# A change to a kernel

A Trainium2 kernel in raw Bass. Each change is traced through the code before it is run; then its result is given, and at the end why.

## The inputs

From the reference program:

~~~python
kernel_name = 'mk_xattn_ffn_d2_seqx_r8_4cc5ed'
~~~

The reference program's inputs, by name, type and shape:

~~~text
x: float32 [32, 128, 128]
ctx_1024: float32 [32, 128, 128]
mask_BxSxS2_ik1: int32 [32, 128, 128]
L0_xattn_Wq: float32 [128, 128]
L0_xattn_Wk: float32 [128, 128]
L0_xattn_Wv: float32 [128, 128]
L0_xattn_Wo: float32 [128, 128]
L0_ffn_W1: float32 [512, 128]
L0_ffn_b1: float32 [512]
L0_ffn_W2: float32 [128, 512]
L0_ffn_b2: float32 [128]
L1_xattn_Wq: float32 [128, 128]
L1_xattn_bq: float32 [128]
L1_xattn_Wk: float32 [32, 128]
L1_xattn_bk: float32 [32]
L1_xattn_Wv: float32 [32, 128]
L1_xattn_bv: float32 [32]
L1_xattn_Wo: float32 [128, 128]
L1_xattn_bo: float32 [128]
L1_xattn_ln_g: float32 [128]
L1_xattn_ln_b: float32 [128]
L1_ffn_wg_red: float32 [16, 128]
L1_ffn_wg: float32 [8, 16]
L1_ffn_w1: float32 [8, 128, 512]
L1_ffn_b1: float32 [8, 512]
L1_ffn_w2: float32 [8, 512, 128]
L1_ffn_b2: float32 [8, 128]
~~~

## The kernel

This version passes the check below. Parts that the changes do not touch are left out, as marked.

~~~python
from contextlib import ExitStack
import numpy as np
import concourse.bass as bass
from concourse import mybir
ALU = mybir.AluOpType
ACT = mybir.ActivationFunctionType
AX = mybir.AxisListType
F32 = mybir.dt.float32
BF16 = mybir.dt.bfloat16
F16 = mybir.dt.float16
I32 = mybir.dt.int32
B, S, D = 32, 128, 128
HEADS, DK = 16, 8
# ... lines 14 to 16 left out
EXPERTS, GATE = 8, 16
QUARTERS = 4
HQ = HEADS // QUARTERS
PAIR = 2 * S
PAIRS = B // 2
BODY = 6
# ... lines 23 to 25 left out
NB = (B - AHEAD) // BODY
QSLOT = (0, 0, 1, 0, 1, 2)
KSLOT = (0, 1, 0, 2, 1, 0)
SLOTS = len(QSLOT)
# ... lines 30 to 36 stand in the diff
RW = 2 * D + 4
SCORE_AT, TOKEN_AT = 2 * D, 2 * D + 1
TOKENS = B * S
# ... lines 40 to 44 left out
def build(nc, a, out):
    ctx = ExitStack()
    with ctx:
        def sb(name, shape, dt=F32):
            return ctx.enter_context(nc.sbuf_tensor(name, shape, dt))
        sems = {}
        def sem(name):
            if name not in sems:
                sems[name] = ctx.enter_context(nc.semaphore(name))
            return sems[name]
        def count(value):
            return max(value, 0) if isinstance(value, int) else value
        bank = [ctx.enter_context(nc.psum_tensor(f"bank{i}", [128, 512], F32)) for i in range(8)]
        SCORE = bank[0:2]
        SCORET = bank[2:4]
# ... lines 60 to 65 stand in the diff
        X = XR[:, :, D:2 * D]
        eye = sb("eye", [128, 128])
        eyeb = sb("eyeb", [128, 128], BF16)
# ... lines 69 to 93 left out
        mask = sb("mask", [128, BODY, 128], BF16)
# ... lines 95 to 102 left out
        rotB = [sb(f"rotB{i}", [128, PAIR]) for i in range(2)]
        full = [sb(f"full{i}", [128, PAIR]) for i in range(2)]
        rest = [sb(f"rest{i}", [128, PAIR]) for i in range(2)]
# ... lines 106 to 122 stand in the diff
        omv = sb("omv", [128, 2])
        orstd = sb("orstd", [128, 1])
        oln = sb("oln", [128, 128])
# ... lines 126 to 134 left out
        def carve(tile, *widths):
            flat = tile[:].rearrange("p h s -> p (h s)").bitcast(F32)
            ends_ = np.cumsum(widths)
# ... lines 138 to 175 left out
        before = sb("before", [128, 128], BF16)
        onesb = sb("onesb", [128, 128], BF16)
        rows_d = nc.dram_tensor("expert_rows", [(EXPERTS + 1) * REGION, RW], F32, kind="Internal").ap()
        xd = a["x"].rearrange("b s d -> s b d")
        maskd = a["mask"].rearrange("b q k -> q b k")
# ... lines 181 to 186 stand in the diff
            (F1[:], a["F1"]), (F2[:], a["F2"].rearrange("(c p) n -> p c n", p=128)), (wgr[:], a["wg"]),
            (eyeb[:], a["eyeb"]), (negI[:], a["negI"]), (upper[:], a["upper"]),
# ... lines 189 to 228 left out
        def is_batch(t):
            return not isinstance(t, int) or 0 <= t < B
        def is_pair(p):
            return not isinstance(p, int) or 0 <= p < PAIRS
        def pair(k):
            return body["i"] * (BODY // 2) + k // 2
# ... lines 235 to 251 left out
        def _(sp):
# ... lines 253 to 258 left out
            def attention(L):
                T0, P0 = L * B, L * PAIRS
                n_kv = (HEADS, KV1)[L]
# ... lines 262 to 356 left out
        def _(pe):
            pe.wait_ge(sem("first_loaded"), FIRST_LOADED)
            def quantize_sums():
                for i in range(2):
                    pe.wait_ge(sem("abs_summed"), count(i + 1))
                    nc.tensor.matmul(bank[i][:, 0:1], ones[:], qred[:, i:i + 1], start=True, stop=True).then_inc(sem("abs_total"), 1)
                pe.wait_ge(sem("gate_unit"), count(5))
                nc.tensor.transpose(bank[2][0:GATE, 0:EXPERTS], wgs[:, 1, :], eye[0:EXPERTS, 0:EXPERTS]).then_inc(sem("gate_T"), 1)
                pe.wait_ge(sem("quantized"), 2)
                pe.wait_ge(sem("gate_unitT"), 1)
            def attention(L):
# ... lines 368 to 380 stand in the diff
                def project_q(k, half):
                    p = pair(k)
                    if is_pair(p) and half <= 1 - L:
                        if half == 0:
                            pe.wait_ge(sem("xnT_ready"), p + P0 + 1)
                            if L == 0:
                                pe.wait_ge(sem("k_rotated"), count(2 * p))
                            else:
                                pe.wait_ge(sem("k_full"), p + P0)
                        mm = nc.tensor.matmul(QK[:, half * PAIR:(half + 1) * PAIR], W0[:, 1, :] if half else WQ, xnT[:],
                                              start=True, stop=True)
                        if half == 1 - L:
                            mm.then_inc(sem("q_projected"), 1)
                def project_k(k, half):
                    p, b = pair(k), turn(k)
                    if is_pair(p) and half <= 1 - L:
                        if half == 0:
# ... lines 398 to 400 left out
                            else:
                                pe.wait_ge(sem("q_full"), p + P0 + 1)
                        mm = nc.tensor.matmul(QK[0:m, half * PAIR:(half + 1) * PAIR], W0[:, 3, :] if half else WK, ctxT[b][:],
# ... lines 404 to 415 stand in the diff
                            if L:
                                mm = nc.tensor.matmul(o, ones[0:1, :], rowsb[0:1, 0, 0:m], start=False, stop=True)
                        mm.then_inc(sem("v_projected"), 1)
                def scores(t, c, k):
                    if not is_batch(t):
                        return
                    pb, tb = turn(k), k % 2
                    if c == 0:
                        pe.wait_ge(sem(f"q_stacked{L}{pb}"), 16 * SLOTS * turns(k))
                        pe.wait_ge(sem(f"k_stacked{L}{pb}"), 16 * SLOTS * turns(k))
                        if L:
                            pe.wait_ge(sem("mask_made"), pair(k) + 1)
                    pe.wait_ge(sem("maxima"), count(4 * (t + T0) + c - 1))
                    o = SCORE[c % 2]
                    if L:
                        nc.tensor.matmul(o[:].rearrange("p (h k) -> p h k", h=HQ), negI[:],
                                         mask[:, k % BODY, :].unsqueeze(1).broadcast_to([128, HQ, 128]),
                                         start=True, stop=False, skip_group_check=True)
                    for i in range(HQ):
                        h = c * HQ + i
                        kv = h if L == 0 else c
                        mm = nc.tensor.matmul(o[:, i * 128:(i + 1) * 128], Qs[pb][0:TERMS, h, tb * S:(tb + 1) * S],
                                              Ks[pb][0:TERMS, kv, tb * S:(tb + 1) * S],
                                              start=(L == 0), stop=True, skip_group_check=bool(L))
                    mm.then_inc(sem("scores_ready"), 1)
                def scoresT(t, c, k):
                    if not is_batch(t):
                        return
# ... lines 444 to 450 stand in the diff
                                         negI[:].unsqueeze(1).broadcast_to([128, HQ, 128]),
                                         start=True, stop=False, skip_group_check=True)
                        mm = nc.tensor.matmul(o[:].rearrange("p (h q) -> p h q", h=HQ), Ks[pb][0:ROWS, c, tb * S:(tb + 1) * S],
                                              Qs[pb][0:ROWS, c * HQ:(c + 1) * HQ, tb * S:(tb + 1) * S],
                                              start=False, stop=True, skip_group_check=True)
                    else:
                        for i in range(HQ):
                            h = c * HQ + i
# ... lines 459 to 482 stand in the diff
                        pe.wait_ge(sem("negmax_split"), 4 * (t + T0) + 4)
                        pe.wait_ge(sem("negmaxT_ready"), count(t + T0))
                        nc.tensor.transpose(MAXT, negp[:].rearrange("p c h -> p (c h)"),
                                            eyeb[:]).then_inc(sem("negmax_transposed"), 1)
                def out_transpose(t):
                    if is_batch(t):
                        if L == 0:
                            pe.wait_ge(sem("out_norm0"), 2 * t + 2)
                        else:
                            pe.wait_ge(sem("out_centred"), t + 1)
                        pe.wait_ge(sem("outT_ready"), count(t + T0))
                        nc.tensor.transpose(OUTT, (onorm if L == 0 else oln)[:], eye[:]).then_inc(sem("out_transposed"), 1)
                def out_project(t):
                    if is_batch(t):
                        if is_batch(t + 3):
                            pe.wait_ge(sem("negmaxT_ready"), t + T0 + 4)
                        pe.wait_ge(sem("outT_ready"), t + T0 + 1)
                        mm = nc.tensor.matmul(OUTP, oT[:], WO, start=True, stop=(L == 0))
                        if L:
                            mm = nc.tensor.matmul(OUTP, ones[0:1, :], rowsb[0:1, 1, :], start=False, stop=True)
                        mm.then_inc(sem("out_projected"), 1)
                def project(j, half):
                    if j % 2 == 0:
                        project_q(j + 6, half)
                    else:
# ... lines 508 to 533 stand in the diff
                    if is_pair(p):
                        pe.wait_ge(sem("f_xn_ready"), 2 * p + 2)
                        pe.wait_ge(sem("f_xnT_ready"), count(p - 1))
                        for h in range(2):
                            mm = nc.tensor.transpose(bank[b][:, h * S:(h + 1) * S], fxn[:, b, h, :], eye[:])
                        mm.then_inc(sem("f_transposed"), 1)
                def up(p, b):
                    if is_pair(p):
                        pe.wait_ge(sem("f_xnT_ready"), p + 1)
                        for c in range(FC):
                            if c % 2 == 0:
                                pe.wait_ge(sem("f_relu"), count(FC * (p - 1) + c + 2))
                            mm = nc.tensor.matmul(bank[2 + c // 2][:, c % 2 * PAIR:(c % 2 + 1) * PAIR], F1[:, c * 128:(c + 1) * 128],
                                                  fxnT[:, b, :], start=True, stop=True)
                            if c % 2 == 1:
                                mm.then_inc(sem("f_up"), 1)
                def down(p, b):
                    pe.wait_ge(sem("f_relu"), FC * (p + 1))
                    for h in range(2):
                        pe.wait_ge(sem("f_added"), count(2 * p + h - 1))
                        for c in range(FC):
                            mm = nc.tensor.matmul(bank[(4, 7)[h]][:, 0:128], hT[:, b, c, h * S:(h + 1) * S], F2[:, c, :],
                                                  start=(c == 0), stop=(c == FC - 1))
                        mm.then_inc(sem("f_down"), 1)
# ... lines 558 to 567 left out
                pe.wait_ge(sem("f_added"), 2 * PAIRS)
            def gate():
                G = B // 4
                def transposes(g):
# ... lines 572 to 574 left out
                    for h in range(4):
                        mm = nc.tensor.transpose(bank[g % 2][:, h * S:(h + 1) * S], XR[:, 4 * g + h, 0:D], eye[:])
                    mm.then_inc(sem("m_transposed"), 1)
# ... lines 578 to 582 left out
                def logits(g):
                    pe.wait_ge(sem("m_reduced_read"), g + 1)
                    pe.wait_ge(sem("logits_centred"), count(g - 1))
                    for h in range(4):
                        mm = nc.tensor.matmul(bank[4 + g % 2][:, h * EXPERTS:(h + 1) * EXPERTS],
                                              xrT[g % 2][:, h * S:(h + 1) * S], wgT[:], start=True, stop=True)
                    mm.then_inc(sem("m_logits"), 1)
                def ranks(g):
# ... lines 591 to 594 left out
                    mm = nc.tensor.matmul(o, before[:], ch.rearrange("p t e -> p (t e)"), start=True, stop=False, skip_group_check=True)
                    for i in range(3):
                        mm = nc.tensor.matmul(o[:, (i + 1) * EXPERTS:].rearrange("p (t e) -> p t e", e=EXPERTS), onesb[:],
                                              ch[:, i:i + 1, :].broadcast_to([128, 3 - i, EXPERTS]),
                                              start=False, stop=(g == 0 and i == 2), skip_group_check=True)
                    if g:
                        pe.wait_ge(sem("summed"), g)
                        mm = nc.tensor.matmul(o.rearrange("p (t e) -> p t e", e=EXPERTS), onesb[:],
# ... lines 603 to 617 left out
            def experts():
                def step(j, r, turn):
# ... lines 620 to 624 left out
                    if not isinstance(j, int) or 0 <= j + 1 < BLOCKS:
# ... lines 626 to 628 left out
                        for c in range(FC):
                            mm = nc.tensor.matmul(bank[1 + n1][:, c * 128:(c + 1) * 128], W1e[n1][:, c * 128:(c + 1) * 128], bxT[n1],
                                                  start=True, stop=True)
                        mm.then_inc(sem("b_up"), 1)
                    if not isinstance(j, int) or 0 <= j < BLOCKS:
# ... lines 634 to 638 left out
                        for c in range(FC):
                            mm = nc.tensor.matmul(bank[4 + r][:, 0:D], bhT[r][:, c * 128:(c + 1) * 128],
# ... lines 641 to 657 left out
        def _(act):
            act.wait_ge(sem("ones_set"), 1)
            nc.scalar.activation(warm[:], ones[:, 0:1], ACT.Exp).then_inc(sem("warm"), 1)
            def attention(L):
                T0, P0 = L * B, L * PAIRS
                def evac_xnT(k):
                    p = pair(k)
                    if is_pair(p):
                        act.wait_ge(sem("xn_transposed"), p + P0 + 1)
                        act.wait_ge(sem("q_projected"), count(p + P0))
                        nc.scalar.copy(xnT[:], XNT).then_inc(sem("xnT_ready"), 1)
                def whole(k, which):
                    p = pair(k)
                    if is_pair(p):
                        m = (128, KV1 * DK)[which]
                        nm = "qk"[which]
                        act.wait_ge(sem(f"{nm}_projected"), p + P0 + 1)
                        act.wait_ge(sem(f"{nm}_pieces"), count(3 * (p + P0)))
                        nc.scalar.activation(full[which][0:m, :], QK[0:m, 0:PAIR], ACT.Identity, bias=cols[0:m, which:which + 1]
                                             ).then_inc(sem(f"{nm}_full"), 1)
                def high(k, which):
                    p = pair(k)
                    if is_pair(p):
                        m = 128 if L == 0 or which == 0 else KV1 * DK
                        nm = "qk"[which]
                        act.wait_ge(sem(f"{nm}_full"), p + P0 + 1)
                        act.wait_ge(sem(f"{nm}_stacked{L}{turn(k - 2)}"), count(16 * SLOTS * turns(k - 2)))
                        nc.scalar.copy(piece[which][0:m, 0, :], full[which][0:m, :]).then_inc(sem(f"{nm}_high"), 1)
                def values(k):
                    p = pair(k)
                    if is_pair(p):
                        n_kv = (HEADS, KV1)[L]
# ... lines 690 to 706 stand in the diff
                        if is_batch(t - 3):
                            act.wait_ge(sem("out_transposed"), (t + T0) - 2)
                        act.wait_ge(sem(f"max_rows{L}{k % 2}"), count(16 * pair(k)))
                        nc.scalar.copy(negpT[k % 2][:], MAXT[0:3 * HEADS, :]).then_inc(sem("negmaxT_ready"), 1)
                def evac_out(t):
                    if is_batch(t):
                        act.wait_ge(sem("out_transposed"), t + T0 + 1)
                        act.wait_ge(sem("out_projected"), count(t + T0))
                        if L == 0:
                            nc.scalar.copy(oT[:], OUTT).then_inc(sem("outT_ready"), 1)
                        else:
                            nc.scalar.activation(oT[:], OUTT, ACT.Identity, bias=cols[:, 3:4], scale=cols[:, 2:3]
                                                 ).then_inc(sem("outT_ready"), 1)
                def normalise(k):
                    p = pair(k)
                    if is_pair(p):
                        act.wait_ge(sem("shifted"), 2 * (p + P0) + 2)
                        act.wait_ge(sem("xn_transposed"), count(p + P0))
                        for i in range(2):
                            x = X[:, 2 * p + i, :] if isinstance(p, int) else X[:, bass.ds(p * 2 + i, 1), :].rearrange("p o d -> p (o d)")
                            nc.scalar.activation(xn[:, i, :], x, ACT.Identity, bias=shift[:, i:i + 1], scale=rstd[:, i:i + 1]
# ... lines 728 to 733 stand in the diff
                        high(j + 5, 0)
                        normalise(j + 7)
# ... lines 736 to 750 left out
            def ffn(early):
                def evac_xnT(p, b):
                    if is_pair(p):
                        act.wait_ge(sem("f_transposed"), p + 1)
                        act.wait_ge(sem("f_up"), count(2 * (p - 1)))
                        nc.scalar.copy(fxnT[:, b, :], bank[b][:, 0:PAIR]).then_inc(sem("f_xnT_ready"), 1)
# ... lines 757 to 819 left out
        def _(pool):
# ... lines 821 to 829 left out
            def rstd_of(name, index, n, mv_, rs_, depth=1):
                pool.wait_ge(sem(name + "_stats"), count(2 * n * (index + 1)))
                pool.wait_ge(sem(name), count(n * (index + 1 - depth)))
                nc.gpsimd.tensor_tensor(rs_, mv_[:, :, 1:2].rearrange("p n o -> p (n o)"), powers[:, 5:5 + n], ALU.add).then_inc(sem(name + "_rstd"), 1)
                pool.wait_ge(sem(name + "_rstd"), 2 * index + 1)
                nc.gpsimd.tensor_tensor(rs_, rs_, powers[:, 0:n], ALU.pow).then_inc(sem(name + "_rstd"), 1)
            def attention(L):
                T0, P0 = L * B, L * PAIRS
                def whole(k, which):
                    p = pair(k)
                    if is_pair(p):
                        nm = "qk"[which]
                        pool.wait_ge(sem(f"{nm}_rotated"), 2 * p + 2)
                        pool.wait_ge(sem(f"{nm}_pieces"), count(3 * (p + P0)))
                        nc.gpsimd.tensor_tensor(full[which][:], rotA[which][:], rotB[which][:], ALU.add).then_inc(sem(f"{nm}_full"), 1)
                def cut(k, which):
                    p = pair(k)
                    if is_pair(p):
                        nm = "qk"[which]
                        m = 128 if L == 0 or which == 0 else KV1 * DK
                        h, f, r, pc = (piece[which][0:m, 0, :], full[which][0:m, :], rest[which][0:m, :], piece[which])
                        pool.wait_ge(sem(f"{nm}_high"), p + P0 + 1)
                        nc.gpsimd.tensor_tensor(pc[0:m, 1, :], f, h, ALU.subtract).then_inc(sem(f"{nm}_pieces"), 1)
# ... lines 853 to 863 stand in the diff
                        pool.wait_ge(sem("out_centred"), count(t))
                        nc.gpsimd.tensor_tensor(orstd[:], omv[:, 1:2], powers[:, 5:6], ALU.add).then_inc(sem("out_rstd"), 1)
                        pool.wait_ge(sem("out_rstd"), 2 * t + 1)
                        nc.gpsimd.tensor_tensor(orstd[:], orstd[:], powers[:, 0:1], ALU.pow).then_inc(sem("out_rstd"), 1)
                def shift_of(p):
                    pool.wait_ge(sem("xn_ready_rstd"), 2 * (p + P0) + 2)
                    nc.gpsimd.tensor_tensor(shift[:], mv[:, :, 0], rstd[:], ALU.mult).then_inc(sem("shifted"), 1)
                    pool.wait_ge(sem("shifted"), 2 * (p + P0) + 1)
                    nc.gpsimd.tensor_tensor(shift[:], zero[:, 0:2], shift[:], ALU.subtract).then_inc(sem("shifted"), 1)
                def step(t, j):
                    k, which = (j + 4, 1) if j % 2 == 0 else (j + 5, 0)
                    if L == 0:
# ... lines 876 to 888 stand in the diff
            for i in range(3):
                nc.gpsimd.memset(Qs[i][0:TERMS], 0.0).then_inc(sem("stacks_cleared"), 1)
# ... lines 891 to 896 left out
            def ffn_rstd(p, b):
                if is_pair(p):
                    rstd_of("f_xn_ready", p, 2, fmv[:, b], frstd[:, b], 2)
            def ffn_bias(p):
                if is_pair(p):
                    pool.wait_ge(sem("f_xn_ready"), 2 * p + 2)
                    x = X[:, 2 * p:2 * p + 2, :] if isinstance(p, int) else X[:, bass.ds(p * 2, 2), :]
                    nc.gpsimd.tensor_tensor(x, x, rowsb[:, 2:3, :].broadcast_to([128, 2, 128]), ALU.add).then_inc(sem("f_biased"), 1)
# ... lines 905 to 916 left out
            nc.gpsimd.tensor_tensor(mrstd[:], mmv[:, :, 1], powers[:, 5:6].broadcast_to([128, B]), ALU.add).then_inc(sem("m_rstd"), 1)
# ... lines 918 to 942 left out
        def _(dve):
            nc.vector.memset(ones[:], 1.0).then_inc(sem("ones_set"), 1)
            nc.vector.memset(XR[:, :, SCORE_AT:RW], 0.0).then_inc(sem("tails_cleared"), 1)
# ... lines 946 to 953 stand in the diff
            def norm_stats(name, index, n, src, st_, mv_):
                for i in range(n):
                    nc.vector.bn_stats(st_[:, i, :], src(i)).then_inc(sem(name + "_stats"), 1)
# ... lines 957 to 960 left out
            def norm_apply(name, index, n, src, mv_, rs_, dst):
                dve.wait_ge(sem(name + "_rstd"), count(2 * (index + 1)))
                for i in range(n):
                    nc.vector.tensor_scalar(dst(i), src(i), mv_[:, i, 0:1], rs_[:, i:i + 1], ALU.subtract, ALU.mult
                                            ).then_inc(sem(name), 1)
            def attention(L):
                T0, P0 = L * B, L * PAIRS
                n_kv = (HEADS, KV1)[L]
                NORM = (2, 4)[L]
# ... lines 970 to 973 left out
                def x_stats(k):
                    p = pair(k)
                    if is_pair(p):
                        dve.wait_ge(sem("xn_ready"), count(2 * (p + P0)))
                        norm_stats("xn_ready", p + P0, 2, x_of(p), stats, mv)
                def rotate(k, which):
                    p = pair(k)
                    if not is_pair(p):
                        return
                    nm = "qk"[which]
                    dve.wait_ge(sem(f"{nm}_projected"), p + P0 + 1)
                    dve.wait_ge(sem(f"{nm}_full"), count(p + P0))
                    for tab, dst, off in ((cosT, rotA, 0), (sinT, rotB, PAIR)):
                        ins = nc.vector.tensor_tensor(
                            dst[which][:].rearrange("p (b s) -> p b s", b=2),
# ... lines 989 to 1009 stand in the diff
                        return
                    dve.wait_ge(sem(f"adj_loaded{turn(k)}"), 16 * turns(k))
                    dve.wait_ge(sem("scoresT_ready"), count(8 * (p + P0) - 16))
                    for i in range(2):
                        ins = nc.vector.scalar_tensor_tensor(mask[:, (k + i) % BODY, :], adj[turn(k)][:, i, :], 0.0, upper[:],
                                                             ALU.is_equal, ALU.max)
                    ins.then_inc(sem("mask_made"), 1)
                def maxima(t, c, k):
                    if is_batch(t):
                        dve.wait_ge(sem("scores_ready"), 4 * (t + T0) + c + 1)
                        nc.vector.tensor_reduce(negmax[:, k % 2, c * HQ:(c + 1) * HQ], SCORE[c % 2][:].rearrange("p (h k) -> p h k", h=HQ),
                                                AX.X, ALU.max, negate=True).then_inc(sem("maxima"), 1)
                def split_max_high(t, k):
                    if is_batch(t):
                        dve.wait_ge(sem("maxima"), 4 * (t + T0) + 4)
                        dve.wait_ge(sem("negmax_transposed"), count(t + T0))
                        nc.vector.tensor_copy(negp[:, 0, :], negmax[:, k % 2, :]).then_inc(sem("negmax_split"), 1)
                def split_max_rest(t, k):
                    if is_batch(t):
                        dve.wait_ge(sem("negmax_split"), 4 * (t + T0) + 1)
                        nm = negmax[:, k % 2, :]
                        nc.vector.tensor_tensor(negrest[:], nm, negp[:, 0, :], ALU.subtract).then_inc(sem("negmax_split"), 1)
# ... lines 1032 to 1052 stand in the diff
                        dve.wait_ge(sem(f"out_norm{L}"), NORM * t + 2)
                        nc.vector.bn_stats(ostat[:], onorm[:]).then_inc(sem(f"out_norm{L}"), 1)
                        dve.wait_ge(sem(f"out_norm{L}"), NORM * t + 3)
                        dve.sem_inc(sem("stats_seen"), 1)
                        nc.vector.bn_aggr(omv[:], ostat[:]).then_inc(sem(f"out_norm{L}"), 1)
                def centre_out(t):
                    if is_batch(t):
                        dve.wait_ge(sem("out_rstd"), 2 * t + 2)
# ... lines 1061 to 1071 stand in the diff
                        x = X[:, t, :] if isinstance(t, int) else X[:, bass.ds(t, 1), :].rearrange("p o d -> p (o d)")
                        nc.vector.tensor_tensor(x, x, OUTP, ALU.add).then_inc(sem("attn_added"), 1)
                def tile_stats(t):
                    if is_batch(t):
                        dve.wait_ge(sem("attn_added"), t + T0 + 1)
                        x = X[:, t, :] if isinstance(t, int) else X[:, bass.ds(t, 1), :].rearrange("p o d -> p (o d)")
                        st = mstats[:, t, :] if isinstance(t, int) else mstats[:, bass.ds(t, 1), :].rearrange("p o d -> p (o d)")
                        nc.vector.bn_stats(st, x).then_inc(sem("m_stats"), 1)
                def step(t, j):
                    split_max_high(t + 1, j + 1)
                    add_out(t - 3)
                    split_max_rest(t + 1, j + 1)
                    maxima(t + 2, 0, j + 2)
                    if L:
# ... lines 1086 to 1107 stand in the diff
                        out_stats(t - 1)
                return step
            def ffn(early):
                def x_of(p):
                    if isinstance(p, int):
                        return lambda i: X[:, 2 * p + i, :]
                    return lambda i: X[:, bass.ds(p * 2 + i, 1), :].rearrange("p o d -> p (o d)")
                def stats_of(p, b):
                    if is_pair(p):
                        norm_stats("f_xn_ready", p, 2, x_of(p), fstats[:, b], fmv[:, b])
                def normalise(p, b):
                    if is_pair(p):
                        dve.wait_ge(sem("f_transposed"), count(p - 1))
                        norm_apply("f_xn_ready", p, 2, x_of(p), fmv[:, b], frstd[:, b], lambda i: fxn[:, b, i, :])
                def add(p):
                    dve.wait_ge(sem("f_biased"), p + 1)
                    for h in range(2):
                        dve.wait_ge(sem("f_down"), 2 * p + h + 1)
                        x = x_of(p)(h)
                        nc.vector.tensor_tensor(x, x, bank[(4, 7)[h]][:, 0:128], ALU.add).then_inc(sem("f_added"), 1)
# ... lines 1128 to 1138 left out
                dve.wait_ge(sem("f_added"), 2 * PAIRS)
            def gate():
# ... lines 1141 to 1150 left out
                def choose(g):
                    tiles = slice(4 * g, 4 * g + 4)
                    src = bank[4 + g % 2][:, 0:4 * EXPERTS].rearrange("p (h e) -> p h e", h=4)
# ... lines 1154 to 1311 left out
def kernel(**inputs):
# ... lines 1313 to 1326 left out
    arrays = {
        "x": g["x"], "ctxT": g["ctx_1024"].reshape(B * S, D).T, "mask": g["mask_BxSxS2_ik1"],
        "W0": np.stack([wq[order].T, wq[swap].T, wk[order].T, wk[swap].T, g["L0_xattn_Wv"].T, g["L0_xattn_Wo"].T]),
        "cosT": cosT, "sinT": sinT, "eye": np.eye(128, dtype=np.float32),
        "eyeb": np.eye(128).astype(ml_dtypes.bfloat16),
        "negI": (np.eye(128) * MASKED).astype(ml_dtypes.bfloat16),
        "upper": np.triu(np.ones((128, 128)), 1).astype(ml_dtypes.bfloat16),
        "W1Q": g["L1_xattn_Wq"][order].T, "W1K": g["L1_xattn_Wk"][order1].T, "W1V": g["L1_xattn_Wv"].T, "W1O": g["L1_xattn_Wo"].T,
        "cols": cols, "bv": g["L1_xattn_bv"], "bo": g["L1_xattn_bo"], "b2": g["L0_ffn_b2"],
        "F1": g["L0_ffn_W1"].T, "F1b": g["L0_ffn_b1"].reshape(FC, 128).T, "F2": g["L0_ffn_W2"].T,
        "WG": g["L1_ffn_wg_red"].T, "wg": g["L1_ffn_wg"],
        "rank": (EXPERTS - np.arange(EXPERTS)).astype(np.float32),
        "M1": g["L1_ffn_w1"], "M1b": g["L1_ffn_b1"].reshape(EXPERTS, FC, 128).transpose(2, 0, 1), "M2": g["L1_ffn_w2"], "M2b": g["L1_ffn_b2"],
    }
    blanks = (DUMMIES + EXPERTS) * 128
    tails = np.zeros((blanks, RW - 2 * D), np.float32)
    tails[:, TOKEN_AT - 2 * D] = (TOKENS + np.arange(blanks, dtype=np.int32)).view(np.float32)
# ... lines 1344 to 1349 stand in the diff
    for name, v in arrays.items():
        v = np.ascontiguousarray(v)
# ... lines 1352 to 1356 left out
    return r.results[0]["out_0"][0:TOKENS].reshape(B, S, D)
~~~

## The check

Each version is built for the chip and then run in the instruction-level simulator with its race detector on. The run must end, and the outputs must be finite and agree with the reference within bounds. A version can fail by a data race, a semaphore race, a deadlock, NaN or inf, wrong values, a read of memory that it has not written, or a refusal by the build. The simulator fills memory that was never written with NaN and refuses most reads of bytes that still belong to an earlier tile.

## Change 1, to the kernel above

~~~diff
--- before.py
+++ after.py
@@ -30,7 +30,9 @@
 TERMS = 96
 ROWS = TERMS + 3
 VW = DK + 1
-VP = 3 * VW
+VCOL = 32
+GROUPS = 4
+PACKED = GROUPS * VW
 SCALE = float(1.0 / np.sqrt(np.float32(DK)))
 MASKED = -float(2.0 ** 100)
 LN_EPS = 1e-5
@@ -60,6 +62,7 @@
         PVOUT = bank[4]
         MAXT = bank[7][:, 256:320].bitcast(BF16)
         XNT, VAL = bank[5][:, 0:PAIR], bank[5][:, PAIR:2 * PAIR]
+        HEADED = bank[5][:, 0:QUARTERS * PACKED]
         QK = bank[6]
         OUTT, OUTP = bank[7][:, 0:128], bank[7][:, 128:256]
         XR = sb("XR", [128, B, RW])
@@ -106,17 +109,14 @@
         piece = [sb(f"piece{i}", [128, 3, PAIR], BF16) for i in range(2)]
         Qs = [sb(f"Qs{i}", [128, HEADS, PAIR], BF16) for i in range(3)]
         Ks = [sb(f"Ks{i}", [128, HEADS, PAIR], BF16) for i in range(3)]
-        vfull = sb("vfull", [128, 2, 128])
-        vrest = sb("vrest", [128, 2, 128])
-        Vp = sb("Vp", [128, BODY, HEADS, 3, VW], BF16)
+        Vc = sb("Vc", [128, BODY, HEADS, VCOL])
+        gather = sb("gather", [128, PACKED])
         negmax = sb("negmax", [128, 2, HEADS])
         negrest = sb("negrest", [128, HEADS])
         negp = sb("negp", [128, 8, HEADS], BF16)
         negpT = [sb(f"negpT{i}", [3 * HEADS, 128], BF16) for i in range(2)]
         P32 = sb("P32", [128, QUARTERS, 512])
-        Ph = sb("Ph", [128, QUARTERS, 512], F16)
-        Pl = sb("Pl", [128, QUARTERS, 512], F16)
-        osum = sb("osum", [128, HEADS, VW])
+        outs = sb("outs", [128, QUARTERS, 128])
         rden = sb("rden", [128, HEADS])
         onorm = sb("onorm", [128, 128])
         ostat = sb("ostat", [128, 6])
@@ -181,6 +181,7 @@
         ctxd = a["ctxT"]
         first_loads = [
             (eye[:], a["eye"]), (W0[:], a["W0"].rearrange("n e m -> e n m")), (cosT[:], a["cosT"]), (sinT[:], a["sinT"]),
+            (gather[:], a["gather"]),
         ]
         first_loads += [(Ks[i][TERMS:ROWS], a["ones"]) for i in range(3)]
         other_loads = [
@@ -368,13 +369,15 @@
                 T0, P0 = L * B, L * PAIRS
                 n_kv = (HEADS, KV1)[L]
                 m = n_kv * DK
+                NORM = (2, 4)[L]
                 WQ, WK, WV, WO = ((W0[:, 0, :], W0[:, 2, :], W0[:, 4, :], W0[:, 5, :]) if L == 0 else
                                   (W1Q[:], W1K[:], W1V[:], W1O[:]))
-                def xn_transposes(k):
+                def xn_transposes(k, t):
                     p = pair(k)
                     if is_pair(p):
                         pe.wait_ge(sem("xn_ready"), 2 * (p + P0) + 2)
-                        pe.wait_ge(sem("v_high"), count((p + P0) - 1))
+                        pe.wait_ge(sem("v_ready"), count((p + P0) - 1))
+                        headed_seen(t - 1)
                         for b in range(2):
                             mm = nc.tensor.transpose(XNT[:, b * S:(b + 1) * S], xn[:, b, :], eye[:])
                         mm.then_inc(sem("xn_transposed"), 1)
@@ -404,12 +407,13 @@
                                               start=True, stop=True)
                         if half == 1 - L:
                             mm.then_inc(sem("k_projected"), 1)
-                def project_v(k):
+                def project_v(k, t):
                     p, b = pair(k), turn(k)
                     if is_pair(p):
-                        pe.wait_ge(sem("v_high"), count(p + P0))
+                        pe.wait_ge(sem("v_ready"), count(p + P0))
                         if is_pair(p + 1):
                             pe.wait_ge(sem("xnT_ready"), p + P0 + 2)
+                        headed_seen(t - 1)
                         for h in range(2):
                             o = VAL[:, h * 128:h * 128 + m]
                             mm = nc.tensor.matmul(o, ctxT[b][:, h * S:(h + 1) * S], WV, start=True, stop=(L == 0))
@@ -444,7 +448,7 @@
                     pb, tb = turn(k), k % 2
                     if c == 0:
                         pe.wait_ge(sem(f"max_rows{L}{tb}"), 16 * (pair(k) + 1))
-                    pe.wait_ge(sem("exp_done"), count(2 * (4 * (t + T0) + c - 1)))
+                    pe.wait_ge(sem("exp_done"), count(4 * (t + T0) + c - 1))
                     o = SCORET[c % 2]
                     if L:
                         nc.tensor.matmul(o[:].rearrange("p (h q) -> p h q", h=HQ), mask[:, k % BODY, :],
@@ -459,24 +463,36 @@
                             mm = nc.tensor.matmul(o[:, i * 128:(i + 1) * 128], Ks[pb][0:ROWS, h, tb * S:(tb + 1) * S],
                                                   Qs[pb][0:ROWS, h, tb * S:(tb + 1) * S], start=True, stop=True)
                     mm.then_inc(sem("scoresT_ready"), 1)
+                def pairs_before(p):
+                    return min(p, PAIRS - 1) if isinstance(p, int) else p
+                def headed_seen(t):
+                    if not isinstance(t, int) or t >= 0:
+                        pe.wait_ge(sem(f"out_norm{L}"), NORM * t + 2)
                 def pv(t, c, k):
                     if not is_batch(t):
                         return
                     if c == 0:
-                        pe.wait_ge(sem("pv_read"), count(t + T0))
-                        pe.wait_ge(sem("v_split"), (pair(k) + P0) + 1)
-                    if c == 1:
-                        pe.wait_ge(sem("lows_dve"), t + T0 + 1)
-                    else:
-                        pe.wait_ge(sem("lows_pool"), 3 * (t + T0) + (1, 1, 2, 3)[c])
-                    pe.wait_ge(sem("exp_done"), 8 * (t + T0) + 2 * c + 2)
+                        pe.wait_ge(sem("outs_ready"), count(t + T0))
+                        pe.wait_ge(sem("v_ready"), (pair(k) + P0) + 1)
+                    pe.wait_ge(sem("exp_done"), 4 * (t + T0) + c + 1)
                     for i in range(HQ):
                         h = c * HQ + i
-                        for n, p in enumerate((Ph, Pl)):
-                            mm = nc.tensor.matmul(PVOUT[:, h * VP:(h + 1) * VP], p[:, c, i * 128:(i + 1) * 128],
-                                                  Vp[:, k % BODY, h if L == 0 else c, :, :].rearrange("p c e -> p (c e)"),
-                                                  start=(n == 0), stop=(n == 1))
+                        mm = nc.tensor.matmul(PVOUT[VCOL * i:VCOL * (i + 1), c * 128:(c + 1) * 128],
+                                              Vc[:, k % BODY, h if L == 0 else c, :], P32[:, c, i * 128:(i + 1) * 128],
+                                              start=True, stop=True)
                     mm.then_inc(sem("pv_done"), 1)
+                def regroup(t, k):
+                    if is_batch(t):
+                        pe.wait_ge(sem("outs_ready"), t + T0 + 1)
+                        headed_seen(t - 1)
+                        if k % 2 == 0:
+                            pe.wait_ge(sem("v_ready"), pairs_before(pair(k + 4)) + P0 + 1)
+                        else:
+                            pe.wait_ge(sem("xnT_ready"), pairs_before(pair(k + 7)) + P0 + 1)
+                        for c in range(QUARTERS):
+                            mm = nc.tensor.matmul(HEADED[:, c * PACKED:(c + 1) * PACKED], outs[:, c, :], gather[:],
+                                                  start=True, stop=True)
+                        mm.then_inc(sem("headed"), 1)
                 def max_transpose(t):
                     pe.wait_ge(sem("attn_added"), count((t + T0) - 3))
                     if is_batch(t):
@@ -508,26 +524,27 @@
                         project_k(j + 5, half)
                 def step(t, j):
                     scores(t + 2, 0, j + 2)
-                    pv(t - 1, 1, j - 1)
+                    pv(t - 1, 3, j - 1)
                     scoresT(t, 0, j)
                     project(j, 0)
                     scoresT(t, 1, j)
                     scores(t + 2, 1, j + 2)
-                    pv(t - 1, 2, j - 1)
+                    regroup(t - 1, j - 1)
+                    pv(t, 0, j)
                     project(j, 1)
                     scoresT(t, 2, j)
                     max_transpose(t + 1)
                     scores(t + 2, 2, j + 2)
                     out_transpose(t - 2)
-                    pv(t - 1, 3, j - 1)
+                    pv(t, 1, j)
                     scoresT(t, 3, j)
                     scores(t + 2, 3, j + 2)
                     if j % 2 == 0:
-                        project_v(j + 4)
+                        project_v(j + 4, t)
                     else:
-                        xn_transposes(j + 7)
+                        xn_transposes(j + 7, t)
                     out_project(t - 2)
-                    pv(t, 0, j)
+                    pv(t, 2, j)
                 return step
             def ffn(early):
                 def transposes(p, b):
@@ -690,17 +707,19 @@
                         src = VAL.rearrange("p (b n) -> p b n", b=2)[:, :, 0:n_kv * DK]
                         j = k % BODY
                         act.wait_ge(sem("v_projected"), p + P0 + 1)
-                        act.wait_ge(sem("v_split"), count(p + P0))
-                        nc.scalar.copy(vfull[:, :, 0:n_kv * DK], src).then_inc(sem("v_full"), 1)
                         act.wait_ge(sem("pv_done"), count(8 * (p + P0) - 16))
-                        nc.scalar.copy(Vp[:, j:j + 2, 0:n_kv, 0, 0:DK], src.rearrange("p b (h d) -> p b h d", d=DK)
-                                       ).then_inc(sem("v_high"), 1)
+                        nc.scalar.copy(Vc[:, j:j + 2, 0:n_kv, 0:DK], src.rearrange("p b (h d) -> p b h d", d=DK)
+                                       ).then_inc(sem("v_ready"), 1)
                 def exps(t, c):
                     if is_batch(t):
                         act.wait_ge(sem("scoresT_ready"), 4 * (t + T0) + c + 1)
                         act.wait_ge(sem("pv_done"), count(4 * (t + T0) + c - 3))
                         nc.scalar.activation(P32[:, c, :], SCORET[c % 2][:], ACT.Exp, scale=SCALE).then_inc(sem("exp_done"), 1)
-                        nc.scalar.activation(Ph[:, c, :], SCORET[c % 2][:], ACT.Exp, scale=SCALE).then_inc(sem("exp_done"), 1)
+                def evac_outs(t):
+                    if is_batch(t):
+                        act.wait_ge(sem("pv_done"), 4 * (t + T0) + 4)
+                        act.wait_ge(sem("headed"), count(t + T0))
+                        nc.scalar.copy(outs[:].rearrange("p c q -> p (c q)"), PVOUT[:]).then_inc(sem("outs_ready"), 1)
                 def evac_max(t, k):
                     if is_batch(t):
                         act.wait_ge(sem("negmax_transposed"), t + T0 + 1)
@@ -728,6 +747,7 @@
                                                  ).then_inc(sem("xn_ready"), 1)
                 def step(t, j):
                     exps(t, 0)
+                    evac_outs(t - 1)
                     if j % 2 == 0:
                         high(j + 4, 1)
                     else:
@@ -853,11 +873,6 @@
                         nc.gpsimd.tensor_tensor(r, f, h, ALU.subtract).then_inc(sem(f"{nm}_pieces"), 1)
                         pool.wait_ge(sem(f"{nm}_pieces"), 3 * (p + P0) + 2)
                         nc.gpsimd.tensor_tensor(pc[0:m, 2, :], r, pc[0:m, 1, :], ALU.subtract).then_inc(sem(f"{nm}_pieces"), 1)
-                def low(t, c):
-                    if is_batch(t):
-                        pool.wait_ge(sem("exp_done"), 8 * (t + T0) + 2 * c + 2)
-                        pool.wait_ge(sem("pv_done"), count(4 * (t + T0) + c - 3))
-                        nc.gpsimd.tensor_tensor(Pl[:, c, :], P32[:, c, :], Ph[:, c, :], ALU.subtract).then_inc(sem("lows_pool"), 1)
                 def out_rstd(t):
                     if is_batch(t):
                         pool.wait_ge(sem("out_norm1"), 4 * t + 4)
@@ -876,13 +891,10 @@
                         whole(k, which)
                     else:
                         out_rstd(t - 2)
-                    low(t - 1, 3)
-                    low(t, 0)
                     cut(k, which)
                     if j % 2 == 0 and is_pair(pair(j + 8)):
                         rstd_of("xn_ready", pair(j + 8) + P0, 2, mv, rstd[:])
                         shift_of(pair(j + 8))
-                    low(t, 2)
                 return step
             step = attention(0)
             run(step, -AHEAD)
@@ -946,8 +958,8 @@
             nc.vector.memset(onesb[:], 1.0).then_inc(sem("ones_set"), 1)
             nc.vector.memset(first[:], 0.0).then_inc(sem("ones_set"), 1)
             nc.vector.memset(negp[:], 0.0).then_inc(sem("ones_set"), 1)
-            nc.vector.memset(Vp[:, :, :, 1:3, DK], 0.0).then_inc(sem("ones_set"), 1)
-            nc.vector.memset(Vp[:, :, :, 0, DK], 1.0).then_inc(sem("ones_set"), 1)
+            nc.vector.memset(Vc[:, :, :, DK + 1:VCOL], 0.0).then_inc(sem("ones_set"), 1)
+            nc.vector.memset(Vc[:, :, :, DK], 1.0).then_inc(sem("ones_set"), 1)
             dve.wait_ge(sem("ones_set"), 6)
             nc.vector.memset(first[0:1, 2, EXPERTS:EXPERTS + 1], -128.0 * B).then_inc(sem("ones_set"), 1)
             dve.wait_ge(sem("ones_set"), 7)
@@ -989,21 +1001,6 @@
                             QK[:, off:off + PAIR].rearrange("p (b s) -> p b s", b=2),
                             tab[:].unsqueeze(1).broadcast_to([128, 2, 128]), ALU.mult)
                         ins.then_inc(sem(f"{nm}_rotated"), 1)
-                def split_v(k):
-                    p, j = pair(k), k % BODY
-                    if not is_pair(p):
-                        return
-                    m = n_kv * DK
-                    f, r = vfull[:, :, 0:m], vrest[:, :, 0:m]
-                    def pieces(c):
-                        return Vp[:, j:j + 2, 0:n_kv, c, 0:DK]
-                    def heads(ap):
-                        return ap.rearrange("p b (h d) -> p b h d", d=DK)
-                    dve.wait_ge(sem("v_high"), p + P0 + 1)
-                    nc.vector.tensor_tensor(heads(r), heads(f), pieces(0), ALU.subtract).then_inc(sem("v_rest"), 1)
-                    nc.vector.tensor_tensor(pieces(1), heads(f), pieces(0), ALU.subtract).then_inc(sem("v_rest"), 1)
-                    dve.wait_ge(sem("v_rest"), 2 * (p + P0) + 2)
-                    nc.vector.tensor_tensor(pieces(2), heads(r), pieces(1), ALU.subtract).then_inc(sem("v_split"), 1)
                 def make_mask(k):
                     p = pair(k)
                     if not is_pair(p):
@@ -1032,21 +1029,17 @@
                         nc.vector.tensor_tensor(negp[:, 1, :], nm, negp[:, 0, :], ALU.subtract).then_inc(sem("negmax_split"), 1)
                         dve.wait_ge(sem("negmax_split"), 4 * (t + T0) + 3)
                         nc.vector.tensor_tensor(negp[:, 2, :], negrest[:], negp[:, 1, :], ALU.subtract).then_inc(sem("negmax_split"), 1)
-                def sum_pieces(t):
-                    if is_batch(t):
-                        dve.wait_ge(sem("pv_done"), 4 * (t + T0) + 4)
-                        nc.vector.tensor_reduce(osum[:], PVOUT[:, 0:HEADS * VP].rearrange("p (h c e) -> p h e c", c=3, e=VW),
-                                                AX.X, ALU.add).then_inc(sem("pv_read"), 1)
+                headed = HEADED.rearrange("p (h e) -> p h e", e=VW)
                 def denominators(t):
                     if is_batch(t):
-                        dve.wait_ge(sem("pv_read"), t + T0 + 1)
-                        nc.vector.reciprocal(rden[:], osum[:, :, DK:VW].rearrange("p h o -> p (h o)")).then_inc(sem(f"out_norm{L}"), 1)
+                        dve.wait_ge(sem("headed"), t + T0 + 1)
+                        nc.vector.reciprocal(rden[:], headed[:, :, DK:VW].rearrange("p h o -> p (h o)")).then_inc(sem(f"out_norm{L}"), 1)
                 def norm_out(t):
                     if is_batch(t):
                         if L == 0:
                             dve.wait_ge(sem("out_transposed"), count(t + T0))
                         dve.wait_ge(sem(f"out_norm{L}"), NORM * t + 1)
-                        nc.vector.tensor_tensor(onorm[:].rearrange("p (h d) -> p h d", d=DK), osum[:, :, 0:DK],
+                        nc.vector.tensor_tensor(onorm[:].rearrange("p (h d) -> p h d", d=DK), headed[:, :, 0:DK],
                                                 rden[:].unsqueeze(2).broadcast_to([128, HEADS, DK]), ALU.mult).then_inc(sem(f"out_norm{L}"), 1)
                 def out_stats(t):
                     if is_batch(t):
@@ -1061,11 +1054,6 @@
                         dve.wait_ge(sem("out_transposed"), count(t + T0))
                         nc.vector.tensor_scalar(oln[:], onorm[:], omv[:, 0:1], orstd[:], ALU.subtract, ALU.mult
                                                 ).then_inc(sem("out_centred"), 1)
-                def low(t, c):
-                    if is_batch(t):
-                        dve.wait_ge(sem("exp_done"), 8 * (t + T0) + 2 * c + 2)
-                        dve.wait_ge(sem("pv_done"), count(4 * (t + T0) + c - 3))
-                        nc.vector.tensor_tensor(Pl[:, c, :], P32[:, c, :], Ph[:, c, :], ALU.subtract).then_inc(sem("lows_dve"), 1)
                 def add_out(t):
                     if is_batch(t):
                         dve.wait_ge(sem("out_projected"), t + T0 + 1)
@@ -1086,22 +1074,18 @@
                         centre_out(t - 2)
                     if j % 2 == 0:
                         x_stats(j + 8)
-                    else:
-                        split_v(j + 3)
-                        if L:
-                            make_mask(j + 3)
+                    elif L:
+                        make_mask(j + 3)
                     maxima(t + 2, 1, j + 2)
                     if L == 0:
                         if j % 2 == 0:
                             rotate(j + 6, 0)
                         else:
                             rotate(j + 5, 1)
-                    low(t, 1)
-                    sum_pieces(t - 1)
+                    denominators(t - 1)
+                    norm_out(t - 1)
                     maxima(t + 2, 2, j + 2)
-                    denominators(t - 1)
                     maxima(t + 2, 3, j + 2)
-                    norm_out(t - 1)
                     if L:
                         tile_stats(t - 3)
                     if L:
@@ -1344,6 +1328,10 @@
     arrays["tails"] = tails
     arrays["before"] = np.triu(np.ones((128, 128)), 1).astype(ml_dtypes.bfloat16)
     arrays["ones"] = np.ones((ROWS - TERMS, HEADS, PAIR), ml_dtypes.bfloat16)
+    gather = np.zeros((GROUPS, VCOL, GROUPS, VW), np.float32)
+    for group in range(GROUPS):
+        gather[group, np.arange(VW), group, np.arange(VW)] = 1.0
+    arrays["gather"] = gather.reshape(128, PACKED)
     arrays["blk"] = np.arange(BLOCKS, dtype=np.float32)
     nc = bacc.Bacc("TRN2", target_bir_lowering=False, num_devices=1)
     feeds, aps = {}, {}
~~~

### Trace

1. Hunks in order.
   - Constants: `VP` is replaced by `VCOL = 32`, `GROUPS = 4`, `PACKED = 36`.
   - `HEADED` is bank 5 columns 0:144, over `XNT` (0:256) and in the bank of `VAL`.
   - Buffers: `vfull`, `vrest`, `Vp`, `Ph`, `Pl`, `osum` go. `Vc` [128,6,16,32], `gather` [128,36] and `outs` [128,4,128] come, all fp32.
   - Loads: `gather` joins `first_loads`.
   - PE: `xn_transposes` and `project_v` take `t` and call `headed_seen(t - 1)`; `v_high` becomes `v_ready`; `exp_done` counts 4 per batch. `pv` writes V-stationary results to bank 4, `regroup` is new, and the step order changes.
   - ACT: `values` makes one copy, `exps` one activation, `evac_outs` is new.
   - Pool: `low` goes.
   - DVE: memsets go to `Vc`; `split_v`, `sum_pieces`, `low` go; `denominators` and `norm_out` read bank 5 and move before `maxima(t + 2, 2)`.
   - Host: the `gather` array.

2. Space. Removed: 1024+1024+5184+4096+4096+576 = 16000 bytes per partition. Added: 12288+144+2048 = 14480. Use shrinks by 1520 bytes.

3. Load. `gather.reshape(128, PACKED)` gives row 32g+e, column 9g+e equal to 1, for e in 0..8. `FIRST_LOADED` is defined in left-out lines, so whether it follows the list length cannot be read. PE waits on it before anything else.

4. Shapes of `pv`. Stationary is `Vc[:, slot, h, :]` (128 keys × 32), moving is `P32[:, c, 128 columns]`, output is partitions 32i:32i+32, columns c*128 onward. Both operands are fp32. The Trainium skill's TensorE page puts a column tile at the output's start partition, 0/32/64/96, which matches i = 0..3. The four quadrants times four `c` fill all 128×512 words, so `evac_outs` reads no unwritten word.

5. Does `start=True` in each `pv` matmul damage earlier `c` results in the same quadrant? The PSUM page says only bits over the bank × quadrant are cleared, not data, and each group here is one matmul. Data of c=0 survives c=1. The same holds for the four `regroup` matmuls. The L=1 `project_v` pair of bias and product is issued back to back per half, with no `regroup` between.

6. Is all of `Vc` written? Columns 9:32 get 0.0, column 8 gets 1.0, columns 0:8 come from `values` for heads below `n_kv`; L=1 uses head `c` only. DVE waits `ones_set` 6 before later work, and PE takes `maxima` from DVE in `scores(0, 2)` before `pv(0, 0)`. The memsets are ordered.

7. Algebra. `HEADED[q, 36c+9g+e]` = sum over p of `outs[p,c,q]*gather[p,9g+e]` = element e of head 4c+g. `rearrange("p (h e)")` with e=9 gives h = 4c+g. Element 8 is the row sum. One PSUM input each for `reciprocal` and `tensor_tensor`: legal. Layout agrees.

8. `exp_done`. `scoresT(t,c)` reuses `SCORET[c%2]` and needs exponential number 4T+c-2 finished, count 4T+c-1: as written. `pv(t,c)` waits 4T+c+1. `exps(t,c)` overwrites `P32[:,c]` after `pv_done` 4T+c-3, which is exactly `pv(t-1,c)`. T=1, c=0: `pv_done` ≥ 1.

9. Bank 4. `pv(t,0)` waits `outs_ready` ≥ T, so `evac_outs(t-1)` has read. `evac_outs(t-1)` waits `pv_done` ≥ 4T and `headed` ≥ T-1, so `regroup(t-2)` has finished with `outs`. FFN `down` also writes bank 4; PE has by then waited `outs_ready` 32 in `regroup(31)`.

10. Bank 5 writers on PE: `regroup(t-1)` mid-step, then `project_v(j+4)` on even j or `xn_transposes(j+7)` on odd j. Can `regroup` write while ACT reads `VAL` or `XNT`?
    - j odd, k=j-1 even: the last bank-5 write was `project_v(k+4)`; the wait is `v_ready` ≥ pair(k+4)+P0+1.
    - j even, k odd: the last was `xn_transposes(k+7)`; the wait is `xnT_ready` ≥ pair(k+7)+P0+1. At j=0, k=-1: pair(6)=3i+3, and the previous body's j=5 gave pair(12)=3(i-1)+6=3i+3.
    - Tail: `min(p, PAIRS - 1)` caps the count at a value that is reached.

11. Can the later writers hit DVE reading `HEADED`? Both call `headed_seen(t - 1)`, which waits `out_norm` ≥ NORM*(t-1)+2, the completion of `norm_out(t-1)`; the newest regroup is t-1. `regroup(t-1)` itself waits for `norm_out(t-2)`. ACT's reads follow those writers, so ACT and DVE never read bank 5 together.

12. Negative waits: a dynamic `headed_seen` with t=0 in L=1 would give -2. But `add_out(t - 3)` and `pv(t - 1, ...)` are unguarded for a dynamic t, so the register loop has to begin past them, though `run` is left out. Static steps are guarded by `t >= 0`.

13. Deadlock, PE in step t. `pv(t-1,3)` needs `exps(t-1,3)`, previous step. `regroup(t-1)` needs `evac_outs(t-1)`, behind `exps(t,0)`, behind `scoresT(t,0)`, which PE has issued. Its `xnT_ready` value was already awaited by `project_q(j+6, 0)` earlier in that step. Its `v_ready` value needs ACT's `values(j+3)`, whose call is in left-out lines. The removed `split_v(j + 3)` needed that same copy before `maxima(t + 2, 1)`, which fits a call at the end of the previous step, but this is not proven.

14. End of step: `headed_seen(t-1)` needs DVE `norm_out(t-1)`. It sits after `maxima(t+2,1)` (scores issued before `regroup`) and, in L=0, after `rotate` (projection issued after `pv(t,0)`). In L=0 it also waits `out_transposed` ≥ T-1, from `out_transpose(t-2)`, issued earlier in the PE step. That one needs `norm_out(t-2)`, from the DVE's previous step. `scores(t+2,3)` needs only `maxima(t+2,1)`, ahead of the moved pair. No cycle.

15. Vc reuse: `values` for pair p overwrites pair p-3 and waits `pv_done` ≥ 8(p+P0)-16, all of batch 2p-5. At step t that is `pv(t-1,3)`, issued early. `project_v` waits `v_ready` ≥ p+P0 before rewriting `VAL`.

16. Removed waits. The `low` waits protected only `Pl`; `v_split`, `lows_*` and `pv_read` vanish with their readers in printed lines. `make_mask` keeps its own `scoresT_ready`. `onorm` reuse on DVE keeps its order: `centre_out(t-2)` is before `denominators(t-1)`, whose `out_norm` increment `norm_out(t-1)` waits for, and L=0 still waits `out_transposed`. Bank 7 waits are unaltered and `max_transpose`, `out_transpose`, `out_project` keep their relative order.

17. Weighing. The riskiest access is `regroup` writing `HEADED` over `XNT` beside `VAL`; the parity-chosen waits of step 10 and `headed_seen` close it. The unseen ACT position of `values` and `FIRST_LOADED` remain as small risks of a hang or race. No printed line fails, so a pass is the forecast.

Verdict before the run: it passes the check (chance of passing: 82 in 100).

### Result

The version passed the check. It also gave the right result on a Trainium2 chip.

## Why change 1 passed

A near version failed with a data race:

~~~text
PsumBankConflict: PSUM bank conflict (core 0): PE WRITE(bank5) and the earlier DVE READ(bank5) both use PSUM bank 5, partitions 0-31, and nothing orders them: the earlier instruction is DVE instruction #492 and engine PE is only synchronized with DVE instructions through #490.
Prior Instruction I-10774 : DVE TensorTensor wait:S[out_norm0]>=57 out=[dt.float32@onorm_set:[[128, 128], [1, 128]]] in=[dt.float32@bank5_set:[[512, 128], [9, 16], [1, 8]], dt.float32@rden_set:[[16, 128], [1, 16], [0, 8]]] op=AluOpType.mult  update:S[out_norm0]++1
[cut]
~~~

From that version to this one:

~~~diff
--- before.py
+++ after.py
@@ -485,4 +485,5 @@
                     if is_batch(t):
                         pe.wait_ge(sem("outs_ready"), t + T0 + 1)
+                        headed_seen(t - 1)
                         if k % 2 == 0:
                             pe.wait_ge(sem("v_ready"), pairs_before(pair(k + 4)) + P0 + 1)
~~~

The weakest place is `regroup` on PE rewriting bank 5 while DVE still reads the previous batch there. `headed_seen(t - 1)` in `regroup` closes it: for batch 29 it waits `out_norm0` ≥ 2·28+2 = 58, the increment of `norm_out(28)`.

The near version lacks only that line. Its message names the DVE multiply that waits `out_norm0` ≥ 57 = 2·28+1, so `norm_out(28)`. It gives the PE side only as a write, likely `regroup(29)` in step 30.

Earlier batches were covered by chance. `scores(t + 2, 1)` precedes `regroup(t - 1)` and waits for `maxima(t+1,3)`, which DVE issues after `norm_out(t-2)`. In step 30 batch 32 does not exist, so that wait disappears. The last one, in `scores(31,3)`, reaches only `maxima(31,1)`, issued before `denominators(28)` and `norm_out(28)`; this fits #490 against #492. The `headed_seen` calls in `xn_transposes` and `project_v` sit under `is_pair(p)`, and step 29 asks for pair 18.

The rule is the PSUM page's: two engines must not access one bank × quadrant at once. The message applies it to partitions 0-31. The passing version also ran correctly on a chip; the near version on a chip is not run.

The trace in hindsight. The forecast was right. Step 11 decided it: "`regroup(t-1)` itself waits for `norm_out(t-2)`", which is the wait the near version lacks. It did not work out that this wait is indispensable only in the tail, where `scores` and the pair-guarded calls drop out. Steps 3 (`FIRST_LOADED`), 12 (the range of the register loop) and 13 (where ACT calls `values`) rested on left-out lines; the pass settles that none of them breaks this version.

To carry over. When a new PE write reuses a PSUM bank that DVE reads, recount its ordering for the last batches of a software pipeline: waits inside stages guarded by `is_batch` or `is_pair` vanish there, so the write needs a wait, its own or an earlier one on PE, that does not vanish there and from which the reader's completion follows.
